# A change to a kernel

A Trainium2 kernel in Tile. Each change is traced through the code before it is run; then its result is given, and at the end why.

## The inputs

From the reference program:

~~~python
kernel_name = 'mk_decoder_postln_d1_seqx_r2_e6e1c2'
~~~

The reference program's inputs, by name, type and shape:

~~~text
x: float32 [16, 256, 512]
ctx_1024: float32 [16, 256, 512]
L0_attn_W_Iq: float32 [512, 128]
L0_attn_W_Ik: float32 [512, 128]
L0_attn_W_Iw: float32 [512, 4]
L0_attn_gate_bias: float32 [4]
L0_attn_head_bias: float32 [16]
L0_attn_W_q: float32 [512, 512]
L0_attn_W_k: float32 [512, 512]
L0_attn_W_v: float32 [512, 512]
L0_attn_W_gv: float32 [512, 512]
L0_attn_W_go: float32 [512, 512]
L0_attn_W_o: float32 [512, 512]
L0_attn_variance_ema: float32 []
L0_xattn_Wq: float32 [512, 512]
L0_xattn_Wkv: float32 [1024, 512]
L0_xattn_Wout: float32 [512, 512]
L0_xattn_lna_g: float32 [512]
L0_xattn_lna_b: float32 [512]
L0_xattn_lnb_g: float32 [32]
L0_xattn_lnb_b: float32 [32]
L0_xattn_Wqh: float32 [32, 32]
L0_xattn_bqh: float32 [32]
L0_xattn_Wkh: float32 [32, 32]
L0_xattn_bkh: float32 [32]
L0_xattn_Wvh: float32 [32, 32]
L0_xattn_bvh: float32 [32]
L0_xattn_theta: float32 []
L0_xattn_threshold: float32 []
L0_xattn_factor: float32 []
L0_xattn_temp: float32 []
L0_ffn_W_in: float32 [512, 2048]
L0_ffn_b_in: float32 [2048]
L0_ffn_W_out: float32 [2048, 512]
L0_ffn_b_out: float32 [512]
~~~

## The kernel

This version passes the check below. Parts that the changes do not touch are left out, as marked.

~~~python
import itertools
import math
from contextlib import ExitStack
import numpy as np
import concourse.bass as bass
import concourse.tile as tile
from concourse import bass_isa, mybir
from concourse.masks import make_identity
from concourse._compat import with_exitstack
F32 = mybir.dt.float32
BF16 = mybir.dt.bfloat16
I32 = mybir.dt.int32
AF = mybir.ActivationFunctionType
ALU = mybir.AluOpType
AX = mybir.AxisListType
PSUM = bass.MemoryType.PSUM
DRAM = bass.MemoryType.DRAM
P = 128
B, T, C = 16, 256, 512
NTOK = B * T
NT = NTOK // P
H, HD, IH = 16, 32, 4
HPI = H // IH
KC = C // P
W0, W1 = 128, 256
SEG = W0 + W1
SEGS = ((0, W0), (W0, W1))
ES = 16
FF = 2048
NF = FF // P
EPS = 1e-5
K_BASE, K_MIN = 256.0, 32.0
SINK = 4
MAGIC = 12582912.0
TWO23 = 8388608.0
NEG = -1.0e30
LOGIT_MIN = -87.33
FAR = 1024.0
RANK0 = 31
TWO40 = 2.0**40
SCALE = 1.0 / math.sqrt(HD)
SHORT = 64
EXP_LOW, EXP_HIGH = -87.8, 88.8
TINY = 2.0**-126
X_STEPS = (2.0**-5, 2.0**-13, 2.0**-21)
W_STEPS = (2.0**-9, 2.0**-17, 2.0**-25)
GS, GB = 8, 16
PIECES, SLOTS = 18, 5
FIRST = 6
VBUFS = 1
PLAN = """
# ... lines 52 to 57 left out
class Kernel:
    def __init__(self, ctx, tc, ap):
        self.ctx, self.tc, self.nc, self.ap = ctx, tc, tc.nc, ap
        self.n = 0
    def pool(self, name, bufs=1, space=None, stack=None):
        kw = {"space": space} if space is not None else {}
        return (stack or self.ctx).enter_context(self.tc.tile_pool(name=name, bufs=bufs, **kw))
    def t(self, pool, shape, tag, dtype=F32, bufs=None):
        self.n += 1
        return pool.tile(list(shape), dtype, tag=tag, name=f"{tag}_{self.n}", bufs=bufs)
    def constants(self):
        nc, ap = self.nc, self.ap
        cp = self.cp = self.pool("const")
        self.ident = self.t(cp, [P, P], "ident")
# ... lines 72 to 84 left out
        nc.sync.dma_start(self.swap, ap["c_swap"])
    def key_constants(self, cp, tp):
        nc = self.nc
        causal = self.t(tp, [P, SEG], "causal")
# ... lines 89 to 120 left out
    def rows(self, name, n):
        return self.ap[name].rearrange("a n -> (a n)").partition_broadcast(P)
    def two_sum(self, a, b, s, e, t):
        v = self.nc.vector
        v.tensor_add(s, a, b)
        v.tensor_sub(t, s, a)
        v.tensor_sub(e, b, t)
        v.tensor_sub(t, s, t)
        v.tensor_sub(t, a, t)
        v.tensor_add(e, e, t)
    def split(self, x, hi, lo):
        v = self.nc.vector
        v.tensor_scalar(hi.bitcast(I32), x.bitcast(I32), LOW12, None, op0=ALU.bitwise_and)
        v.tensor_sub(lo, x, hi)
# ... lines 135 to 168 left out
        p2 = tl("p2", I32)
        v.tensor_scalar(p2, k, 126.0, TWO23, op0=ALU.add, op1=ALU.mult)
# ... lines 171 to 173 left out
    def gates(self, stack):
        nc, ap = self.nc, self.ap
        v = nc.vector
        NO = NT * IH
# ... lines 178 to 192 left out
        self.sp = self.pool("sel", 2, stack=stack)
        self.ps = self.pool("ps1", 1, PSUM, stack=stack)
        self.gate_sums(lanes)
    def gate_steps(self, st, ps, c):
        nc, v = self.nc, self.nc.vector
        p1 = self.pool("g1", 1, stack=st)
        p2 = self.pool("g2", 2, stack=st)
# ... lines 200 to 224 left out
        def new_block():
            blocks.append([self.t(p1, [P, GB, P], f"bd{k}", BF16, bufs=2) for k in range(5)])
            return self.gate_blocks(blocks[-1], coef, starts[len(blocks) - 1])
        def new_parts(n):
            parts[n] = self.t(p2, [P, GS, C], "xl", BF16, bufs=3)
            return self.gate_parts(p2, ps, raw.pop(n) if n in raw else self.gate_load(p2, n), parts[n])
        parts = {}
        for step in new_parts(0):
            pass
        stack = ExitStack()
# ... lines 235 to 239 left out
        first = len(nc.cur_bb.bb.instructions)
# ... lines 241 to 272 left out
    def gate_load(self, pool, n):
        raw = self.t(pool, [P, 2 * C], "xraw", bufs=3)
        self.nc.sync.dma_start(raw, self.ap["xg"][n * P : (n + 1) * P, :])
        return raw
# ... lines 277 to 281 left out
        part = [self.t(pool, [P, C], f"wpart{k}", BF16) for k in range(4)]
# ... lines 283 to 312 left out
    def gate_parts(self, pool, ps, raw, out):
# ... lines 314 to 319 left out
        for a in range(4):
# ... lines 321 to 331 left out
            if a < 3:
                yield True
                for n in range(2):
                    self.add(res[:, n, :], self.minus, part[:, n, :], False)
    def gate_small(self, ps, blocks, place, parts, i):
        out = self.t(ps, [P, C], "small", bufs=2)
        for k in range(2, 5):
            self.mm(out, blocks[place[0]][k][:, place[1], :], parts[:, i, :], k == 2, k == 4)
        return out
    def gate_sums(self, lanes):
        nc = self.nc
        v = nc.vector
        NO = NT * IH
# ... lines 345 to 362 left out
        self.first = self.proj[0]
    def load_x(self, pool, src):
        nc = self.nc
        self.x = self.t(pool, [P, NT, C], "x")
        for b in range(B):
            eng = nc.scalar if b % 2 else nc.sync
            eng.dma_start(self.x[:, 2 * b : 2 * b + 2, :], src[b])
    def sequence(self, b):
        return self.ap["x"].rearrange("(n p) c -> p n c", p=P)[:, 2 * b : 2 * b + 2, :]
    def attention(self):
        nc, ap = self.nc, self.ap
        dram = self.pool("mid", 1, DRAM)
# ... lines 375 to 396 left out
        first = len(self.nc.cur_bb.bb.instructions)
# ... lines 398 to 462 left out
    def in_order(self, first):
        info = mybir.DependencyInfo(mybir.DependencyClass.NoSync, mybir.DependencyReason.DATA)
        engine = mybir.EngineType
        last = {}
        for ins in self.nc.cur_bb.bb.instructions[first:]:
            e = ins.engine
            if e in (engine.PE, engine.DVE, engine.Activation, engine.Pool):
                if e in last:
                    self.tc.add_manual_dep(ins, last[e], info, reason="order of the trace")
                last[e] = ins.name
    def load_weight(self, name):
        pool = self.keep if name in ("W_q", "W_k", "W_v", "W_gv") else self.wp
        w = self.W[name] = self.t(pool, [P, KC, self.ap[name].shape[1]], name)
        self.nc.scalar.dma_start(w, self.ap[name].rearrange("(c p) m -> p c m", p=P))
    def load_attention_constants(self, wp):
        nc, ap = self.nc, self.ap
        self.cos = self.t(wp, [P, T], "cos")
        self.sin = self.t(wp, [P, T], "sin")
        nc.scalar.dma_start(self.cos, ap["c_cos"])
        nc.scalar.dma_start(self.sin, ap["c_sin"])
        self.bias = self.t(wp, [P, IH], "bias")
        nc.scalar.dma_start(self.bias, self.rows("gate_bias", IH))
        ema = self.ema = self.t(wp, [P, 1], "ema")
        nc.scalar.dma_start(ema, self.rows("variance_ema", 1))
    def mm(self, out, lhsT, rhs, start=True, stop=True):
        self.nc.tensor.matmul(out, lhsT, rhs, start=start, stop=stop)
    def add(self, out, lhsT, rhs, start):
        self.nc.tensor.matmul(out, lhsT, rhs, start=start, stop=True, skip_group_check=True)
    def load_xT(self, pool, b):
        xT = self.t(pool, [P, KC, T], "xT", bufs=1)
        self.nc.sync.dma_start(xT, self.ap["xT"].rearrange("(c p) n -> p c n", p=P)[:, :, b * T : (b + 1) * T])
        return xT
    def project(self, b, begun=False):
# ... lines 496 to 499 left out
        xT = self.load_xT(self.pj, b) if b else self.xT0
        later = self.later = []
        def product(name, c):
            ps = self.t(self.ps, [P, T], "mm", bufs=2)
            for k in range(KC):
                self.mm(ps, W["W_" + name][:, k, c * P : (c + 1) * P], xT[:, k, :], k == 0, k == KC - 1)
            return ps
        def rows(name, i):
            ps = self.t(self.ps, [P, C], "mm", bufs=2)
            for k in range(KC):
                self.mm(ps, xT[:, k, i * P : (i + 1) * P], W["W_" + name][:, k, :], k == 0, k == KC - 1)
            return ps
        def copy(out, ps):
            nc.scalar.copy(out, ps)
            if later:
                later.pop(0)()
# ... lines 516 to 531 left out
                    def each(f, a, b):
                        for n in range(KC):
                            f(a[:, n, :], a[:, n, :], b[:, n, :] if len(b.shape) > 2 else b)
# ... lines 535 to 560 left out
    def logits(self, pj, b, i):
        h = slice(i * HD, (i + 1) * HD)
        ps = self.t(self.ps, [P, SEG], "w", bufs=2)
        self.mm(ps, self.neg_ident, self.unseen, True, False)
        for s, (o, w) in enumerate(SEGS):
            self.mm(ps[:, o : o + w], pj["Iq"][h, s * P : (s + 1) * P], pj["Ik"][h, 0:w], False, s == 1)
        return dict(b=b, i=i, logits=ps)
    def gated(self, sel, k):
        nc, i = self.nc, sel["i"]
        if k == 0:
            gate = sel["gate"] = self.t(self.sp, [P, SEG], "gate", bufs=2)
            nc.vector.tensor_scalar(gate, sel["logits"], self.bias[:, i : i + 1], LOGIT_MIN, op0=ALU.add, op1=ALU.max)
        gate = sel["gate"]
        if k == 1:
            nc.scalar.activation(gate, gate, AF.Exp, scale=-1.0)
        elif k == 2:
            nc.gpsimd.tensor_scalar(gate, gate, 1.0, 1.0, op0=ALU.add, op1=ALU.mult)
    def importance(self, sel, k):
# ... lines 579 to 603 left out
        else:
            sel["sorted"] = [self.t(self.sp, [P, w], f"sorted{s}") for s, (o, w) in enumerate(SEGS)]
    def scaled(self, sel, j):
        if j == 0:
            sel["vv"] = self.t(self.sp, [P, HPI, SEG], "vv", bufs=VBUFS)
        h = sel["i"] * HPI + j
        self.nc.vector.tensor_scalar(sel["vv"][:, j, :], sel["u"], self.chf[:, h : h + 1], TINY,
                          op0=ALU.mult, op1=ALU.max)
    def sort(self, sel, part, parts):
        v = self.nc.vector
        for (o, w), list_ in zip(SEGS, sel["sorted"]):
            last = min(w, self.depth) // 8
            n = last // parts
            for r in range(part * n, (part + 1) * n):
                src = (sel["u"] if r == 0 else sel["rest"])[:, o : o + w]
                top = list_[:, 8 * r : 8 * r + 8]
                v.max(top, src)
                if r + 1 < last:
                    v.match_replace(sel["rest"][:, o : o + w], top, src, -4.0)
# ... lines 623 to 626 left out
        k, r, up, seen = (self.t(self.sp, shape, n) for n in ("count", "kr", "kup", "kseen"))
# ... lines 628 to 630 left out
        g.tensor_tensor(up, r, k, op=ALU.subtract)
        g.tensor_scalar(up, up, 0.0, 1.0, op0=ALU.is_gt, op1=ALU.mult)
        g.tensor_tensor(k, r, up, op=ALU.subtract)
# ... lines 634 to 672 left out
    def compare(self, sel, j):
        if j == 0:
            sel["sign"] = self.t(self.sp, [P, HPI, SEG], "sign", BF16)
            sel["signs"] = self.t(self.sp, [P, 2, HPI], "signs")
        for s, (o, w) in enumerate(SEGS):
            self.nc.scalar.activation(sel["sign"][:, j, o : o + w], sel["vv"][:, j, o : o + w], AF.Sign,
                                      bias=sel["thr"][:, s, j : j + 1], scale=TWO40,
                                      accum_out=sel["signs"][:, s, j : j + 1])
    def limits(self, sel):
        v = self.nc.gpsimd
        sel["limit"] = self.t(self.sp, [P, 2, HPI], "limit")
        v.tensor_sub(sel["limit"], sel["signs"], sel["k"])
    def tied(self, sel, part):
        nc = self.nc
        if part == 0:
            sel["off"] = self.t(self.sp, [P, HPI, SEG], "off", BF16, bufs=1)
        ps = self.t(self.ps, [P, 2, SEG], "w", BF16, bufs=2)
        for k in range(2):
            for n in range(3):
                nc.tensor.transpose(ps[:, k, n * P : (n + 1) * P], sel["sign"][:, 2 * part + k, n * P : (n + 1) * P],
                                    self.ident_bf)
        nc.scalar.activation(sel["off"][:, 2 * part : 2 * part + 2, :], ps, AF.Square)
# ... lines 695 to 698 left out
        ps = self.t(self.ps, [P, SEG], "w", bufs=2)
# ... lines 700 to 707 left out
    def scores(self, pj, sel):
        i = sel["i"]
        ps = sel["sc"] = self.t(self.ps, [P, HPI, C], "sc", bufs=1)
        for j in range(HPI):
            self.mm(ps[:, j, 0:SEG], self.neg_ident, sel["drop"][:, j, :], True, False)
        for s, (o, w) in enumerate(SEGS):
            for j in range(HPI):
                d = slice(j * HD, (j + 1) * HD)
                self.mm(ps[:, j, o : o + w], pj["q"][d, i, s * P : (s + 1) * P], pj["k"][d, i, 0:w], False, s == 1)
    def maxima(self, sel, s):
        v = self.nc.vector
        if s == 0:
            sel["nmax"] = self.t(self.sp, [P, 2, HPI], "nmax")
        nmax = sel["nmax"]
        o, w = SEGS[s]
        v.tensor_reduce(nmax[:, s, :], sel["sc"][:, :, o : o + w], AX.X, ALU.max)
    def exponentials(self, sel, j):
        if j == 0:
            self.nc.scalar.mul(sel["nmax"], sel["nmax"], -SCALE)
            sel["p"] = self.t(self.sp, [P, HPI, SEG], "p", bufs=1)
            sel["total"] = self.t(self.sp, [P, 2, HPI], "total")
        for s, (o, w) in enumerate(SEGS):
            self.nc.scalar.activation(sel["p"][:, j, o : o + w], sel["sc"][:, j, o : o + w], AF.Exp,
                                      bias=sel["nmax"][:, s, j : j + 1], scale=SCALE,
                                      accum_out=sel["total"][:, s, j : j + 1])
    def normalise(self, sel, j):
        if j == 0:
            self.nc.vector.reciprocal(sel["total"], sel["total"])
        for s, (o, w) in enumerate(SEGS):
            part = sel["p"][:, j, o : o + w]
            self.nc.gpsimd.tensor_scalar(part, part, sel["total"][:, s, j : j + 1], 1.0, op0=ALU.mult, op1=ALU.mult)
# ... lines 739 to 750 left out
        for part in range(2):
# ... lines 752 to 761 left out
    def gather(self, pj, sel, k):
        i = sel["i"]
        if k == 0:
            sel["avs"] = self.t(self.sp, [P, T], "avs")
            self.nc.scalar.copy(sel["avs"], sel["av"])
        else:
            self.nc.gpsimd.tensor_mul(pj["av"][:, i, :], sel["avs"], pj["go"][:, i, :])
    def out_projection(self, pj, b, k):
# ... lines 770 to 773 left out
        xs, s = pj["xs"], k % 2
# ... lines 775 to 784 left out
        else:
# ... lines 786 to 788 left out
            if s:
                self.nc.sync.dma_start(self.mid[b], xs)
    def row_norm(self, pool, x):
        nc = self.nc
        st = self.t(pool, [P, 6], "ln_s")
        ag = self.t(pool, [P, 2], "ln_a")
        nc.vector.bn_stats(st, x)
        nc.vector.bn_aggr(ag, st)
        nc.vector.tensor_scalar_add(ag[:, 1:2], ag[:, 1:2], EPS)
        nc.gpsimd.tensor_tensor(ag[:, 1:2], ag[:, 1:2], self.half_neg[:, 0:1], op=ALU.pow)
        return ag
    def normalised(self, out, x, ag):
        self.nc.vector.tensor_scalar(out, x, ag[:, 0:1], ag[:, 1:2], op0=ALU.subtract, op1=ALU.mult)
    def layer_norm(self, pool, out, x):
        self.normalised(out, x, self.row_norm(pool, x))
    def cross(self):
# ... lines 805 to 807 left out
        dram = self.pool("normed", 1, DRAM)
        self.x = [self.t(dram, [P, 2, C], f"x{b}") for b in range(B)]
        with ExitStack() as st:
# ... lines 811 to 822 left out
            W = self.W
# ... lines 824 to 847 left out
                def one():
                    self.layer_norm(self.fp, x[:, n, :], x[:, n, :])
                    self.largest(2 * b + n, x[:, n, :])
                    if n:
                        nc.sync.dma_start(self.x[b][:, 1, :], x[:, 1, :])
                    else:
                        nc.vector.memset(self.xmax[0:ES, 2 * b : 2 * b + 1], 0.0)
                        nc.sync.dma_start(self.x[b][ES:P, 0, :], x[ES:P, 0, :])
                yield one
    def largest(self, n, x):
        self.nc.vector.tensor_reduce(self.xmax[:, n : n + 1], x, AX.X, ALU.max, apply_absolute_value=True)
    def load_cross_weights(self):
        chunks = lambda n: self.ap[n].rearrange("(c p) m -> p c m", p=P)
        W, sync = self.W, self.nc.sync
        sync.dma_start(self.xT0.rearrange("p c t -> p (c t)").rearrange("p (g n) -> p g n", g=2),
                       self.ap["ctx"].rearrange("(g p) n -> p g n", p=P))
        for name, src in (("W_q", chunks("Wq")), ("W_k", chunks("Wkv")[:, :, 0:C]), ("W_v", chunks("Wkv")[:, :, C:]),
                          ("W_gv", chunks("Wout"))):
            sync.dma_start(W[name], src)
    def load_cross_constants(self, wp):
        nc, ap = self.nc, self.ap
        def load(name, shape, src, eng):
            t = self.t(wp, shape, name)
            eng.dma_start(t, src)
            return t
# ... lines 873 to 906 left out
        same = self.t(self.pj, [P, KC, P], "same", bufs=1)
# ... lines 908 to 920 left out
        on, off, sc = (known[n] for n in ("t_on", "t_off", "t_sc"))
        v.tensor_scalar(on, temp, 1.0, None, op0=ALU.not_equal)
        yield
        v.scalar_tensor_tensor(on, temp, 0.0, on, op0=ALU.is_gt, op1=ALU.mult)
# ... lines 925 to 927 left out
        v.scalar_tensor_tensor(sc, on, temp, off, op0=ALU.mult, op1=ALU.add)
# ... lines 929 to 931 left out
        v.scalar_tensor_tensor(sc, on, sc, off, op0=ALU.mult, op1=ALU.add)
# ... lines 933 to 938 left out
    def cross_rope(self):
# ... lines 940 to 943 left out
        def tmp(w, dt=F32):
            nonlocal n
            n += 1
            return self.made_of[f"rp{n}"]
        inv = float(np.float32(1.0) / np.float32(220.0))
        f, hi, lo, rem = (tmp(1) for _ in range(4))
        v.tensor_scalar_mul(f, self.theta, inv)
        yield
        v.tensor_scalar(hi.bitcast(I32), f.bitcast(I32), LOW12, None, op0=ALU.bitwise_and)
        yield
        v.tensor_sub(lo, f, hi)
        yield
        v.scalar_tensor_tensor(rem, hi, -220.0, self.theta, op0=ALU.mult, op1=ALU.add)
        yield
        v.scalar_tensor_tensor(rem, lo, -220.0, rem, op0=ALU.mult, op1=ALU.add)
        yield
        v.scalar_tensor_tensor(f, rem, inv, f, op0=ALU.mult, op1=ALU.add)
# ... lines 961 to 965 left out
        yield
        v.tensor_scalar(a, a, f, None, op0=ALU.mult)
        yield
        c1 = 6.28125
        c2 = 2.0 * math.pi - c1
        v.tensor_scalar(k, a, 1.0 / (2.0 * math.pi), MAGIC, op0=ALU.mult, op1=ALU.add)
        yield
        v.tensor_scalar_add(k, k, -MAGIC)
        yield
        v.tensor_scalar(kh.bitcast(I32), k.bitcast(I32), LOW12, None, op0=ALU.bitwise_and)
        yield
        v.scalar_tensor_tensor(a, kh, -c1, a, op0=ALU.mult, op1=ALU.add)
# ... lines 978 to 983 left out
        yield
        v.tensor_scalar(a, a, 3.1415925, -3.1415925, op0=ALU.min, op1=ALU.max)
        yield
        self.sin2, self.cos2 = tmp(ES), tmp(ES)
# ... lines 988 to 991 left out
        yield
        v.tensor_tensor(r, r, a, op=ALU.min)
        yield
        v.tensor_scalar_add(r, r, math.pi / 2)
# ... lines 996 to 998 left out
    def features(self, x, tag):
        nc = self.nc
        ps = self.t(self.ps, [P, KC, P], "tp", bufs=2)
        for c in range(KC):
            nc.tensor.transpose(ps[:, c, :], x[:, c * P : (c + 1) * P], self.ident)
        out = self.t(self.fp, [P, KC, P], tag)
        nc.scalar.copy(out, ps)
        return out
    def norm_features(self, x, tag):
        nc = self.nc
        v = nc.vector
        ps = self.t(self.ps, [P, P], "mm", bufs=2)
# ... lines 1011 to 1019 left out
        ps = self.t(self.ps, [P, P], "mm", bufs=2)
        for c in range(KC):
            self.mm(ps, self.all_mean, sq[:, c, :], c == 0, c == KC - 1)
        r = self.t(self.fp, [P, P], "rf", bufs=2)
        nc.scalar.activation(r, ps, AF.Sqrt, bias=self.eps)
        v.reciprocal(r, r)
        yield True
# ... lines 1027 to 1032 left out
    def norm_heads(self, pair, between):
        nc = self.nc
        v = nc.vector
        cen = []
        for n, (x, _) in enumerate(pair):
            ps = self.t(self.ps, [P, KC, P], "mm", bufs=2)
            self.mm(ps, self.head_mean, x)
            c = self.t(self.fp, [P, KC, P], "cen", bufs=4)
            v.tensor_sub(c, x, ps)
            cen.append(c)
            yield True
        sq = []
        for n in range(2):
            s = self.t(self.fp, [P, KC, P], "sq", bufs=2)
            nc.scalar.activation(s, cen[n], AF.Square)
            sq.append(s)
        yield True
        st = self.t(self.ps, [P, 2, H], "mm", bufs=2)
        for n in range(2):
            for c in range(KC):
                self.mm(st[:, n, 4 * c : 4 * c + 4], sq[n][:, c, :], self.head_mean[:, ::HD])
        r = self.t(self.fp, [P, 2, H], "rh", bufs=2)
        v.tensor_scalar_add(r, st, EPS)
        nc.gpsimd.tensor_tensor(r, r, self.half_neg[:, 0:1].unsqueeze(2).to_broadcast([P, 2, H]), op=ALU.pow)
        yield True
        yield from between
        out = []
        for n, (_, (g, b)) in enumerate(pair):
            ps = self.t(self.ps, [P, KC, P], "mm", bufs=2)
            for c in range(KC):
                for j in range(HPI):
                    one = r[:, n, 4 * c + j : 4 * c + j + 1]
                    self.mm(ps[j * HD : (j + 1) * HD, c, :], one.to_broadcast([P, HD]), self.ident)
            o = self.t(self.fp, [P, KC, P], "nh", bufs=4)
            v.scalar_tensor_tensor(o, cen[n], g, ps, op0=ALU.mult, op1=ALU.mult)
            if n:
                v.tensor_scalar(o, o, b, 0.0, op0=ALU.add, op1=ALU.add)
            else:
                nc.scalar.activation(o, o, AF.Identity, bias=b)
            out.append(o)
            yield True
        return out
    def cross_product(self, w, x, tag, rope):
        nc = self.nc
        ps = self.t(self.ps, [P, KC, P], "mm", bufs=2)
# ... lines 1078 to 1080 left out
        out = self.t(self.fp, [P, KC, P], tag)
        nc.scalar.copy(out, ps)
        yield True
        if rope:
# ... lines 1085 to 1087 left out
            view = lambda a: a.rearrange("p c (b i) -> p (c b) i", i=ES)
            turn = lambda a: a.unsqueeze(1).to_broadcast([P, KC * 8, ES])
            nc.vector.tensor_mul(view(rot), view(ps), turn(self.sin2))
            nc.gpsimd.tensor_mul(view(out), view(out), turn(self.cos2))
            nc.gpsimd.tensor_add(out, out, rot)
            yield True
        return out
    def focus(self, sides, extra):
        extra = iter(extra)
        ends, runs = [], []
        for xq, xkv, count, tag in sides:
            part = self.t(self.fp, [P, 2], "part" + tag)
            kept = [[], []]
            runs += [self.focus_tile(f"{tag}{g}", xq[g], xkv and xkv[g], kept[g], part[:, g : g + 1])
                     for g in range(2)]
            ends.append((part, kept, count, tag))
        begun, turn, behind = [], 0, 18 // len(runs)
        while begun or runs:
            if runs and turn % behind == 0:
                begun.append(runs.pop(0))
            turn += 1
            begun = [r for r in begun if next(r, None)]
            if turn % 2:
                one = next(extra, None)
                if one:
                    one()
# ... lines 1114 to 1116 left out
    def chosen(self, part, kept, count, tag):
        v = self.nc.vector
        ps = self.t(self.ps, [P, 2], "mm", bufs=2)
        self.mm(ps, self.all_mean, part)
        diff, stop, go = (self.t(self.fp, [P, 1], n) for n in ("diff", "stop", "go"))
        v.tensor_reduce(diff, ps, AX.X, ALU.add)
        v.tensor_scalar_mul(diff, diff, C / count)
        v.scalar_tensor_tensor(stop, diff, self.factor, self.limit, op0=ALU.mult, op1=ALU.add)
# ... lines 1125 to 1127 left out
        for g in range(2):
            o = self.t(self.fp, [P, KC, P], f"{tag}{g}")
            v.tensor_scalar(o, kept[g][1], stop, None, op0=ALU.mult)
            v.scalar_tensor_tensor(o, kept[g][2], go, o, op0=ALU.mult, op1=ALU.add)
            out.append(o)
        return out
    def focus_tile(self, g, xq, xkv, kept, change):
        nc = self.nc
        v, gp = nc.vector, nc.gpsimd
        nq = yield from self.norm_features(xq() if callable(xq) else xq, f"n{g}")
        q = yield from self.cross_product(self.wq, nq, f"q{g}", True)
        if xkv is not None:
            nq = yield from self.norm_features(xkv, f"n{g}")
        k = yield from self.cross_product(self.wk, nq, f"k{g}", True)
        vv = yield from self.cross_product(self.wv, nq, f"v{g}", False)
        for it in range(3):
            lin = {}
            for name, x in (("q", q), ("k", k), ("v", vv)):
                ps = self.t(self.ps, [P, KC, P], "mm", bufs=2)
                self.mm(ps, self.bd[name], x)
                lin[name] = self.t(self.fp, [P, KC, P], "ql" if name == "q" else f"{name}{g}",
                                   bufs=2 if name == "q" else 1)
                nc.scalar.activation(lin[name], ps, AF.Identity, bias=self.lb[name])
                yield True
            k, vv = lin["k"], lin["v"]
            vt = self.t(self.fp, [P, KC, P], f"n{g}")
            def turned():
                ps = self.t(self.ps, [P, KC, P], "mm", bufs=2)
                for c in range(KC):
                    nc.tensor.transpose(ps[:, c, :], vv[:, c, :], self.ident)
                nc.scalar.copy(vt, ps)
                yield True
            qn, kn = yield from self.norm_heads(((lin["q"], self.lnb["q"]), (k, self.lnb["k"])), turned())
# ... lines 1161 to 1170 left out
            for j in range(HPI):
                m = nmax[:, j * KC : (j + 1) * KC]
                v.tensor_reduce(m, sc[j], AX.X, ALU.max)
                v.tensor_scalar_mul(m, m, -SCALE)
                for c in range(KC):
                    n = j * KC + c
                    nc.scalar.activation(p[:, n, :], sc[j][:, c, :], AF.Exp, bias=nmax[:, n : n + 1], scale=SCALE,
                                         accum_out=total[:, n : n + 1])
                yield True
            v.reciprocal(total, total)
            pT = self.t(self.fp, [P, HPI, KC, P], "pT")
            for j in range(HPI):
                sl = slice(j * KC, (j + 1) * KC)
                gp.tensor_mul(p[:, sl, :], p[:, sl, :], total[:, sl].unsqueeze(2).to_broadcast([P, KC, P]))
                ps = self.t(self.ps, [P, KC, P], "tp", bufs=2)
                for c in range(KC):
                    nc.tensor.transpose(ps[:, c, :], p[:, j * KC + c, :], self.ident)
                if j < 3:
                    v.tensor_copy(pT[:, j], ps)
                else:
                    nc.scalar.copy(pT[:, j], ps)
                yield True
            av = self.t(self.ps, [P, KC, P], "mm", bufs=2)
# ... lines 1194 to 1197 left out
            ai = self.t(self.fp, [P, KC, P], f"ai{g}{it % 2}")
            nc.scalar.copy(ai, av)
            yield True
            kept.append(ai)
            if it == 1:
                d = self.t(self.fp, [P, KC, P], "sq", bufs=2)
                v.tensor_sub(d, kept[1], kept[0])
                v.tensor_reduce(change, d.rearrange("p c t -> p (c t)"), AX.X, ALU.add, apply_absolute_value=True)
            if it < 2:
                gp.tensor_add(q, q, ai)
            yield True
    def whole(self, x, scale, top):
        v = self.nc.vector
        v.tensor_scalar(x, x, scale, MAGIC, op0=ALU.mult, op1=ALU.add)
        v.tensor_scalar(x, x, -MAGIC, top, op0=ALU.add, op1=ALU.min)
    def scales(self, amax, scale, inv, top):
        v = self.nc.vector
        v.tensor_scalar_max(amax, amax, 1e-8)
        v.reciprocal(scale, amax)
        v.tensor_scalar_mul(scale, scale, top)
        v.tensor_scalar_mul(inv, amax, 1.0 / top)
    def tensor_scales(self, pool, part, tag):
        nc = self.nc
        one, amax, scale, inv = (self.t(pool, [P, 1], tag + n) for n in ("one", "amax", "scale", "inv"))
        nc.vector.tensor_reduce(one, part, AX.X, ALU.max)
        nc.gpsimd.partition_all_reduce(amax, one, P, bass_isa.ReduceOp.max)
        self.scales(amax, scale, inv, 32767.0)
        return scale, inv
    def feed_constants(self):
        nc, ap = self.nc, self.ap
        fp = self.ff = self.pool("ffn", 1)
        self.wo = self.t(fp, [P, NF, C], "wo", BF16)
        self.wi = self.t(fp, [P, KC, FF], "wi", BF16)
        self.b_in = self.t(fp, [P, NF], "b_in")
        self.b_out = self.t(fp, [P, C], "b_out")
        nc.sync.dma_start(self.b_in, ap["b_in"])
        nc.scalar.dma_start(self.b_out, self.rows("b_out", C))
        self.magic = self.t(fp, [P, 1], "magic")
        nc.vector.memset(self.magic, MAGIC)
        self.inv_in, self.inv_out = (self.t(fp, [P, NF], n) for n in ("inv_in", "inv_out"))
        self.w_amax, self.w_scale = (self.t(fp, [P, 2 * NF], n) for n in ("w_amax", "w_scale"))
        self.xmax = self.t(fp, [P, NT + 2], "xmax")
    def ffn_weights(self):
        nc, ap = self.nc, self.ap
        v = nc.vector
        for f in range(NF):
            rows = slice(f * P, (f + 1) * P)
            for n, name in enumerate(("W_in", "W_out")):
                def one():
                    raw = self.t(self.xp, [P, C], name)
                    nc.sync.dma_start(raw, ap[name][rows, :])
                    at = slice(2 * f + n, 2 * f + n + 1)
                    amax, scale = self.w_amax[:, at], self.w_scale[:, at]
                    v.tensor_reduce(amax, raw, AX.X, ALU.max, apply_absolute_value=True)
                    self.scales(amax, scale, (self.inv_out if n else self.inv_in)[:, f : f + 1], 127.0)
                    self.whole(raw, scale, 127.0)
                    v.tensor_scalar_max(self.wo[:, f, :] if n else raw, raw, -128.0)
                    if n == 0:
                        pt = self.t(self.ps, [P, KC, P], "mm", bufs=2)
                        for c in range(KC):
                            nc.tensor.transpose(pt[:, c, :], raw[:, c * P : (c + 1) * P], self.ident)
                        nc.scalar.copy(self.wi[:, :, rows], pt)
                yield one
    def ffn(self, out):
        nc, ap = self.nc, self.ap
        v = nc.vector
        TB = 4
        NB = NT // TB
        wi, wo, b_in, b_out, magic, inv_in, inv_out = (
            self.wi, self.wo, self.b_in, self.b_out, self.magic, self.inv_in, self.inv_out)
        with ExitStack() as st:
            fp = self.pool("ffn2", 1, stack=st)
            dram = self.pool("spill", 1, DRAM, stack=st)
            p3 = self.pool("down", 3, stack=st)
            xs, xi = self.tensor_scales(fp, self.xmax, "x")
            v.tensor_scalar(inv_in, inv_in, xi, None, op0=ALU.mult)
            hmax = self.t(fp, [P, NB * NF], "hmax")
            spilled = []
            with ExitStack() as s2:
                p2 = self.pool("up", 2, stack=s2)
                ps = self.pool("ps3", 3, PSUM, stack=s2)
                for b in range(NB):
                    xb = self.t(p2, [P, TB, C], "xb")
                    for n in range(0, TB, 2):
                        nc.sync.dma_start(xb[:, n : n + 2, :], self.x[(b * TB + n) // 2])
                    xT = self.t(p2, [P, 2, KC, TB * P], "xT", BF16)
                    for n in range(TB):
                        xq = self.t(p2, [P, C], "xq")
                        v.tensor_scalar(xq, xb[:, n, :], xs, MAGIC, op0=ALU.mult, op1=ALU.add)
                        v.tensor_scalar(xq, xq, -MAGIC, 32767.0, op0=ALU.add, op1=ALU.min)
                        pt = self.t(ps, [P, KC, P], "tp")
                        for c in range(KC):
                            nc.tensor.transpose(pt[:, c, :], xq[:, c * P : (c + 1) * P], self.ident)
                        hi, lo = (xT[:, k, :, n * P : (n + 1) * P] for k in range(2))
                        nc.scalar.copy(hi, pt)
                        v.scalar_tensor_tensor(lo, pt, -32768.0, hi, op0=ALU.max, op1=ALU.subtract)
                    sp = self.t(dram, [P, NF, TB * P], f"h{b}")
                    spilled.append(sp)
                    for f in range(NF):
                        ph = self.t(ps, [P, TB * P], "up")
                        for c in range(KC):
                            for k in range(2):
                                self.mm(ph, wi[:, c, f * P : (f + 1) * P], xT[:, k, c, :],
                                        c + k == 0, c + k == KC)
                        h = self.t(p2, [P, TB * P], "h", bufs=4)
                        nc.scalar.activation(h, ph, AF.Gelu, bias=b_in[:, f : f + 1], scale=inv_in[:, f : f + 1])
                        n = b * NF + f
                        v.tensor_reduce(hmax[:, n : n + 1], h, AX.X, ALU.max, apply_absolute_value=True)
                        (nc.sync if f % 2 else nc.gpsimd).dma_start(sp[:, f, :], h)
            hs, hi = self.tensor_scales(fp, hmax, "h")
            v.tensor_scalar(inv_out, inv_out, hi, None, op0=ALU.mult)
            with ExitStack() as s2:
                p2, ps = p3, self.pool("ps4", 2, PSUM, stack=s2)
                for b in range(NB):
                    xb = self.t(p2, [P, TB, C], "xb", bufs=2)
                    for n in range(0, TB, 2):
                        nc.scalar.dma_start(xb[:, n : n + 2, :], self.x[(b * TB + n) // 2])
                    pd = [self.t(ps, [P, C], f"down{n}") for n in range(TB)]
                    Q = 4
                    for f0 in range(0, NF, Q):
                        h = self.t(p2, [P, Q, TB * P], "hq")
                        (nc.sync if (f0 // Q) % 2 else nc.scalar).dma_start(h, spilled[b][:, f0 : f0 + Q, :])
                        nc.scalar.activation(h, h, AF.Identity, bias=magic, scale=hs)
                        v.tensor_scalar(h, h, -MAGIC, 32767.0, op0=ALU.add, op1=ALU.min)
                        for f in range(Q):
                            v.tensor_scalar(h[:, f, :], h[:, f, :], -32768.0, inv_out[:, f0 + f : f0 + f + 1],
                                            op0=ALU.max, op1=ALU.mult)
                        part = [self.t(p2, [P, Q, TB * P], f"part{k}", BF16, bufs=2) for k in range(3)]
                        nc.scalar.copy(part[0], h)
                        v.tensor_sub(h, h, part[0])
                        nc.scalar.copy(part[1], h)
                        v.tensor_sub(part[2], h, part[1])
                        for n in range(TB):
                            for f in range(Q):
                                for k in range(3):
                                    self.mm(pd[n], part[k][:, f, n * P : (n + 1) * P], wo[:, f0 + f, :],
                                            f0 + f + k == 0, f0 + f + k == NF + 1)
                    for n in range(TB):
                        xs = xb[:, n, :]
                        y = self.t(p2, [P, C], "y")
                        v.tensor_add(y, pd[n], b_out)
                        nc.gpsimd.tensor_add(y, y, xs)
                        self.layer_norm(p2, y, y)
                        nc.sync.dma_start(out[(b * TB + n) * P : (b * TB + n + 1) * P, :], y)
def rope_tables():
    dim = HD
    f = np.float32
    ext = 131072 / 4096
    scaled = f(10000.0 * ext ** (dim / (dim - 2)))
    idx = np.arange(0, dim, 2, dtype=f) / f(dim)
    inv = f(1.0) / scaled ** idx
    extra = f(1.0) / f(10000.0) ** idx
    wave = f(2.0 * math.pi) / extra
    ramp = np.clip((wave - f(1.0)) / f(31.0), f(0.0), f(1.0))
    scale = f(1.0) + f(31.0) * ramp
    fr = np.arange(T, dtype=f)[:, None] / scale[None, :] * inv[None, :]
    emb = np.concatenate([fr, fr], axis=1)[:, ::2]
    pair = (np.arange(P) % HD) // 2
    a = np.ascontiguousarray(emb[:, pair].T)
    sign = np.where(np.arange(P) % 2, f(1.0), f(-1.0)).reshape(P, 1)
    return np.cos(a).astype(f), sign * np.sin(a).astype(f)
def swap_matrix():
    m = np.zeros((P, P), np.float32)
    i = np.arange(0, P, 2)
    m[i + 1, i] = -1.0
    m[i, i + 1] = 1.0
    return m
def base_frequencies():
    mel = 2595.0 * np.log10(1.0 + 4000.0 / 200.0)
    lin = np.linspace(0.0, mel, HD // 2)
    fb = (200.0 * (10.0 ** (lin / 2595.0) - 1.0) / 1000.0).astype(np.float32)
    return np.ascontiguousarray(fb[(np.arange(P) % HD) // 2].reshape(P, 1))
@with_exitstack
def kernel_body(ctx, tc, ap, out):
    k = Kernel(ctx, tc, ap)
    k.constants()
    k.keep = k.pool("keep", 1)
    with ExitStack() as st:
        k.wp = k.pool("w1", 1, stack=st)
        k.gates(st)
        k.attention()
    k.cross()
    k.ffn(out)
def gate_tokens(x):
    a = x.reshape(8, C, C // 32, 4, 2, 4)
    return a.transpose(2, 3, 0, 5, 4, 1).reshape(C // 32 * P, 2 * C)
def gate_rows(w):
    a = w.reshape(C // 4, 4, IH).transpose(1, 0, 2).reshape(4, C)
    return np.tile(a, (P // 4, 1))
def layout(inputs):
# ... lines 1388 to 1392 left out
    per_head = lambda v: np.tile(v, P // HD).reshape(P, 1)
    def blocks(w):
        m = np.zeros((P, P), w.dtype)
        for i in range(0, P, HD):
            m[i : i + HD, i : i + HD] = w.T
        return m
    r = {"x": a["x"].reshape(NTOK, C), "xT": a["x"].reshape(NTOK, C).T,
         "xg": gate_tokens(a["x"].reshape(NTOK, C)), "wg": gate_rows(attn("W_Iw")), "ctx": a["ctx_1024"][:, :ES].reshape(B * ES, C)}
    for n in ("W_Iq", "W_Ik", "W_q", "W_k", "W_v", "W_gv", "W_go", "W_o"):
# ... lines 1402 to 1415 left out
    r["W_in"], r["W_out"] = ffn("W_in").T, ffn("W_out")
    r["b_in"], r["b_out"] = ffn("b_in").reshape(NF, P).T, row(ffn("b_out"))
    r["c_swap"], r["c_fb"] = swap_matrix(), base_frequencies()
    r["c_cos"], r["c_sin"] = rope_tables()
    return {n: np.ascontiguousarray(v) for n, v in r.items()}
def kernel(**inputs):
# ... lines 1422 to 1425 left out
    for n, a in layout(inputs).items():
        arrays[f"in_{n}_dram"] = a
        ap[n] = nc.dram_tensor(f"in_{n}_dram", a.shape, mybir.dt.from_np(a.dtype), kind="ExternalInput").ap()
    out = nc.dram_tensor("out_0_dram", (NTOK, C), F32, kind="ExternalOutput").ap()
# ... lines 1430 to 1434 left out
~~~

## The check

Each version is built for the chip and then run in the instruction-level simulator with its race detector on. The run must end, and the outputs must be finite and agree with the reference within bounds. A version can fail by a data race, a semaphore race, a deadlock, NaN or inf, wrong values, a read of memory that it has not written, or a refusal by the build. The simulator fills memory that was never written with NaN and refuses most reads of bytes that still belong to an earlier tile. Tile gives a tile its slot at its first write; tiles of one tag take their slots in the order in which the code first writes them, while other ready work may be reordered; a deadlock over slots is found when the kernel is built.

## Change 1, to the kernel above

~~~diff
--- before.py
+++ after.py
@@ -1263,82 +1263,153 @@
         v = nc.vector
         TB = 4
         NB = NT // TB
-        wi, wo, b_in, b_out, magic, inv_in, inv_out = (
-            self.wi, self.wo, self.b_in, self.b_out, self.magic, self.inv_in, self.inv_out)
+        inv_in, inv_out = self.inv_in, self.inv_out
         with ExitStack() as st:
             fp = self.pool("ffn2", 1, stack=st)
-            dram = self.pool("spill", 1, DRAM, stack=st)
             p3 = self.pool("down", 3, stack=st)
             xs, xi = self.tensor_scales(fp, self.xmax, "x")
             v.tensor_scalar(inv_in, inv_in, xi, None, op0=ALU.mult)
             hmax = self.t(fp, [P, NB * NF], "hmax")
-            spilled = []
             with ExitStack() as s2:
-                p2 = self.pool("up", 2, stack=s2)
-                ps = self.pool("ps3", 3, PSUM, stack=s2)
-                for b in range(NB):
-                    xb = self.t(p2, [P, TB, C], "xb")
-                    for n in range(0, TB, 2):
-                        nc.sync.dma_start(xb[:, n : n + 2, :], self.x[(b * TB + n) // 2])
-                    xT = self.t(p2, [P, 2, KC, TB * P], "xT", BF16)
-                    for n in range(TB):
-                        xq = self.t(p2, [P, C], "xq")
-                        v.tensor_scalar(xq, xb[:, n, :], xs, MAGIC, op0=ALU.mult, op1=ALU.add)
-                        v.tensor_scalar(xq, xq, -MAGIC, 32767.0, op0=ALU.add, op1=ALU.min)
-                        pt = self.t(ps, [P, KC, P], "tp")
-                        for c in range(KC):
-                            nc.tensor.transpose(pt[:, c, :], xq[:, c * P : (c + 1) * P], self.ident)
-                        hi, lo = (xT[:, k, :, n * P : (n + 1) * P] for k in range(2))
-                        nc.scalar.copy(hi, pt)
-                        v.scalar_tensor_tensor(lo, pt, -32768.0, hi, op0=ALU.max, op1=ALU.subtract)
-                    sp = self.t(dram, [P, NF, TB * P], f"h{b}")
-                    spilled.append(sp)
-                    for f in range(NF):
-                        ph = self.t(ps, [P, TB * P], "up")
-                        for c in range(KC):
-                            for k in range(2):
-                                self.mm(ph, wi[:, c, f * P : (f + 1) * P], xT[:, k, c, :],
-                                        c + k == 0, c + k == KC)
-                        h = self.t(p2, [P, TB * P], "h", bufs=4)
-                        nc.scalar.activation(h, ph, AF.Gelu, bias=b_in[:, f : f + 1], scale=inv_in[:, f : f + 1])
-                        n = b * NF + f
-                        v.tensor_reduce(hmax[:, n : n + 1], h, AX.X, ALU.max, apply_absolute_value=True)
-                        (nc.sync if f % 2 else nc.gpsimd).dma_start(sp[:, f, :], h)
+                self.ffn_up(self.pool("up", 2, stack=s2), self.pool("ps3", 3, PSUM, stack=s2),
+                            self.pool("spill", 1, DRAM, stack=st), TB, NB, xs, hmax)
             hs, hi = self.tensor_scales(fp, hmax, "h")
             v.tensor_scalar(inv_out, inv_out, hi, None, op0=ALU.mult)
             with ExitStack() as s2:
-                p2, ps = p3, self.pool("ps4", 2, PSUM, stack=s2)
-                for b in range(NB):
-                    xb = self.t(p2, [P, TB, C], "xb", bufs=2)
-                    for n in range(0, TB, 2):
-                        nc.scalar.dma_start(xb[:, n : n + 2, :], self.x[(b * TB + n) // 2])
-                    pd = [self.t(ps, [P, C], f"down{n}") for n in range(TB)]
-                    Q = 4
-                    for f0 in range(0, NF, Q):
-                        h = self.t(p2, [P, Q, TB * P], "hq")
-                        (nc.sync if (f0 // Q) % 2 else nc.scalar).dma_start(h, spilled[b][:, f0 : f0 + Q, :])
-                        nc.scalar.activation(h, h, AF.Identity, bias=magic, scale=hs)
-                        v.tensor_scalar(h, h, -MAGIC, 32767.0, op0=ALU.add, op1=ALU.min)
-                        for f in range(Q):
-                            v.tensor_scalar(h[:, f, :], h[:, f, :], -32768.0, inv_out[:, f0 + f : f0 + f + 1],
-                                            op0=ALU.max, op1=ALU.mult)
-                        part = [self.t(p2, [P, Q, TB * P], f"part{k}", BF16, bufs=2) for k in range(3)]
-                        nc.scalar.copy(part[0], h)
-                        v.tensor_sub(h, h, part[0])
-                        nc.scalar.copy(part[1], h)
-                        v.tensor_sub(part[2], h, part[1])
-                        for n in range(TB):
-                            for f in range(Q):
-                                for k in range(3):
-                                    self.mm(pd[n], part[k][:, f, n * P : (n + 1) * P], wo[:, f0 + f, :],
-                                            f0 + f + k == 0, f0 + f + k == NF + 1)
-                    for n in range(TB):
-                        xs = xb[:, n, :]
-                        y = self.t(p2, [P, C], "y")
-                        v.tensor_add(y, pd[n], b_out)
-                        nc.gpsimd.tensor_add(y, y, xs)
-                        self.layer_norm(p2, y, y)
-                        nc.sync.dma_start(out[(b * TB + n) * P : (b * TB + n + 1) * P, :], y)
+                self.ffn_down(p3, self.pool("ps4", 2, PSUM, stack=s2), TB, NB, hs, out)
+    def ffn_up(self, pool, ps, dram, TB, NB, xs, hmax):
+        nc = self.nc
+        v = nc.vector
+        xb, xT, xq, pt = {}, {}, {}, {}
+        self.spilled = []
+        def load(b):
+            xb[b] = self.t(pool, [P, TB, C], "xb")
+            for n in range(0, TB, 2):
+                nc.sync.dma_start(xb[b][:, n : n + 2, :], self.x[(b * TB + n) // 2])
+        def quantise(b, n):
+            q = xq[b, n] = self.t(pool, [P, C], "xq")
+            v.tensor_scalar(q, xb[b][:, n, :], xs, MAGIC, op0=ALU.mult, op1=ALU.add)
+            v.tensor_scalar(q, q, -MAGIC, 32767.0, op0=ALU.add, op1=ALU.min)
+        def turn(b, n):
+            if n == 0:
+                xT[b] = self.t(pool, [P, 2, KC, TB * P], "xT", BF16)
+            p = pt[b, n] = self.t(ps, [P, KC, P], "tp")
+            for c in range(KC):
+                nc.tensor.transpose(p[:, c, :], xq[b, n][:, c * P : (c + 1) * P], self.ident)
+        def parts(b, n):
+            hi, lo = (xT[b][:, k, :, n * P : (n + 1) * P] for k in range(2))
+            nc.scalar.copy(hi, pt[b, n])
+            v.scalar_tensor_tensor(lo, pt[b, n], -32768.0, hi, op0=ALU.max, op1=ALU.subtract)
+        load(0)
+        first = len(nc.cur_bb.bb.instructions)
+        for n in range(TB):
+            for f in (quantise, turn, parts):
+                f(0, n)
+        for b in range(NB):
+            sp = self.t(dram, [P, NF, TB * P], f"h{b}")
+            self.spilled.append(sp)
+            for f in range(NF):
+                ahead, at = divmod(f - 1, 3)
+                ahead = ahead if b + 1 < NB and 0 <= ahead < TB else None
+                if f == 0 and b + 1 < NB:
+                    load(b + 1)
+                if ahead is not None and at == 1:
+                    turn(b + 1, ahead)
+                ph = self.t(ps, [P, TB * P], "up")
+                for c in range(KC):
+                    for k in range(2):
+                        self.mm(ph, self.wi[:, c, f * P : (f + 1) * P], xT[b][:, k, c, :],
+                                c + k == 0, c + k == KC)
+                if ahead is not None and at == 1:
+                    parts(b + 1, ahead)
+                h = self.t(pool, [P, TB * P], "h", bufs=4)
+                nc.scalar.activation(h, ph, AF.Gelu, bias=self.b_in[:, f : f + 1], scale=self.inv_in[:, f : f + 1])
+                n = b * NF + f
+                if ahead is not None and at == 0:
+                    quantise(b + 1, ahead)
+                v.tensor_reduce(hmax[:, n : n + 1], h, AX.X, ALU.max, apply_absolute_value=True)
+                (nc.sync if f % 2 else nc.gpsimd).dma_start(sp[:, f, :], h)
+        self.in_order(first)
+    def ffn_down(self, pool, ps, TB, NB, hs, out):
+        nc = self.nc
+        v = nc.vector
+        Q = 4
+        chunks = [(b, f0) for b in range(NB) for f0 in range(0, NF, Q)]
+        hq, part, xb, pd, y, ag = {}, {}, {}, {}, {}, {}
+        def load(i):
+            if i >= len(chunks):
+                return
+            b, f0 = chunks[i]
+            hq[i] = self.t(pool, [P, Q, TB * P], "hq")
+            (nc.sync if i % 2 else nc.scalar).dma_start(hq[i], self.spilled[b][:, f0 : f0 + Q, :])
+        def rounded(i):
+            if i < len(chunks):
+                nc.scalar.activation(hq[i], hq[i], AF.Identity, bias=self.magic, scale=hs)
+        def limited(i):
+            if i < len(chunks):
+                v.tensor_scalar(hq[i], hq[i], -MAGIC, 32767.0, op0=ALU.add, op1=ALU.min)
+        def scaled(i):
+            if i < len(chunks):
+                f0 = chunks[i][1]
+                for f in range(Q):
+                    v.tensor_scalar(hq[i][:, f, :], hq[i][:, f, :], -32768.0, self.inv_out[:, f0 + f : f0 + f + 1],
+                                    op0=ALU.max, op1=ALU.mult)
+        def split(i, k):
+            if i >= len(chunks):
+                return
+            if k == 0:
+                part[i] = [self.t(pool, [P, Q, TB * P], f"part{n}", BF16, bufs=2) for n in range(3)]
+            if k % 2 == 0:
+                nc.scalar.copy(part[i][k // 2], hq[i])
+            else:
+                v.tensor_sub(hq[i] if k == 1 else part[i][2], hq[i], part[i][k // 2])
+        def summed(b, n):
+            y[b, n] = self.t(pool, [P, C], "y")
+            v.tensor_add(y[b, n], pd[b][n], self.b_out)
+            nc.gpsimd.tensor_add(y[b, n], y[b, n], xb[b][:, n, :])
+        def measured(b, n):
+            ag[b, n] = self.row_norm(pool, y[b, n])
+        def stored(b, n):
+            self.normalised(y[b, n], y[b, n], ag[b, n])
+            nc.sync.dma_start(out[(b * TB + n) * P : (b * TB + n + 1) * P, :], y[b, n])
+        tiles = [(b, n) for b in range(NB) for n in range(TB)]
+        def behind(i):
+            for f, late in ((stored, 2), (measured, 1), (summed, 0)):
+                if 0 <= i - TB - late < len(tiles):
+                    f(*tiles[i - TB - late])
+        for i in range(3):
+            load(i)
+        first = len(nc.cur_bb.bb.instructions)
+        for i in range(2):
+            rounded(i)
+            limited(i)
+            scaled(i)
+        for k in range(4):
+            split(0, k)
+        for i, (b, f0) in enumerate(chunks):
+            if f0 == 0:
+                pd[b] = [self.t(ps, [P, C], f"down{n}") for n in range(TB)]
+            for n in range(TB):
+                for f in range(Q):
+                    for k in range(3):
+                        self.mm(pd[b][n], part[i][k][:, f, n * P : (n + 1) * P], self.wo[:, f0 + f, :],
+                                f0 + f + k == 0, f0 + f + k == NF + 1)
+            split(i + 1, 0)
+            behind(i)
+            split(i + 1, 1)
+            rounded(i + 2)
+            split(i + 1, 2)
+            limited(i + 2)
+            split(i + 1, 3)
+            scaled(i + 2)
+            load(i + 3)
+            if f0 == 0:
+                xb[b] = self.t(pool, [P, TB, C], "xb", bufs=2)
+                for n in range(0, TB, 2):
+                    nc.sync.dma_start(xb[b][:, n : n + 2, :], self.x[(b * TB + n) // 2])
+        for i in range(len(chunks), len(chunks) + TB + 2):
+            behind(i)
+        self.in_order(first)
 def rope_tables():
     dim = HD
     f = np.float32
~~~

### Trace

1. The diff, hunk by hunk.
- `ffn`: drops the aliases for `wi`, `wo`, `b_in`, `b_out`, `magic`. The "spill" DRAM pool is now opened on `st` after "up" and "ps3". The two loops become calls.
- `ffn_up`: tags `xb`, `xT`, `xq`, `h` (SBUF), `tp`, `up` (PSUM) and `h{b}` (DRAM). Block b+1 is quantised and transposed inside block b's f-loop, then `in_order(first)` runs.
- `ffn_down`: tags `hq`, `part0..2`, `xb`, `y`, `ln_s`, `ln_a`, `down0..3`. It is a software pipeline over 32 chunks, with the epilogue delayed by `behind`. The `xb` loads move from scalar to sync, and `in_order(first)` runs at the end.

2. Pool order. Does opening "spill" on the outer stack after the inner pools break a nesting rule? At the close of `s2`, "ps3" and "up" go while "spill" stays open. `attention` does the like: `dram = self.pool("mid", 1, DRAM)` goes on `self.ctx` while "w1" is open on `st`, and "w1" closes first in `kernel_body`. DRAM pools take no SBUF or PSUM room. "down" is still opened before "up". Closed by that passing nesting.

3. Space. "up": xb 2×8 KiB, xT 2×8 KiB, xq 2×2 KiB, h 4×2 KiB, as before. "down": hq 3×8, parts 3×2×4, xb 2×8, y 3×2 KiB and small statistics, with unchanged tags and counts. PSUM: tp 3 plus up 3 is 6 banks, then down0..3 × 2 is 8 banks, all of the 8 that the Trainium skill's PSUM page gives. No growth.

4. `ffn_up` index runs. `divmod(f - 1, 3)`: f=0 gives (-1,2), so `ahead` is None. f=1 gives (0,0), so `quantise(b+1,0)`. f=2 gives (0,1), so turn and parts. f=4,5 do tile 1, f=7,8 tile 2, f=10,11 tile 3. f=13 gives ahead=4, rejected by `ahead < TB`. All four tiles of `xT[b+1]` are therefore written at f=11 of block b, before block b+1's first matmul. For b=7, `b + 1 < NB` is false, so nothing is built ahead. Block 0 is filled by the prologue. The `xb[b+1]` load is traced at f=0, before `quantise` at f=1.

5. Slots in `ffn_up` under `in_order`. The pinned order can turn a forward wait into a cycle, so each tag's re-use is safe if it follows the old tile's last access in the trace.
- `xT[b+1]` is first written by `nc.scalar.copy(hi, ...)` at f=2 of block b. The slot's old owner `xT[b-1]` was last read by block b-1's f=15 matmuls. Backward.
- `xb[b+1]` re-uses `xb[b-1]`, last read by `quantise(b-1,3)` at f=10 of block b-2 (in the prologue for b=1). Backward.
- `xq`: the tile two earlier was read by its `turn`, three f-steps after its own turn's predecessor; at f=7 `quantise(·,2)` needs the turn at f=2. Backward.
- `tp`, 3 slots: each is read by `parts` in the same f. Backward.
- `up`, 3 slots: ph f needs the Gelu of f-3. `h`, 4 slots: h f needs the reduce and store of f-4. Backward.
Within one f: PE does turn then matmuls; ACT does the copy of `parts` then Gelu; DVE does `lo`, or quantise, then the reduce. `lo` waits for `hi` on ACT, which waits only for the transposes. No cycle.

6. Accumulation flags. Up: start only at c=0,k=0; stop at c+k==4, met only at c=3,k=1. `turn` stands between matmul groups, not inside one, and writes another bank, so no `first_mm` clears a partial sum of `up`. Down: start at f0+f+k==0, once; stop at 17, met only at f=15,k=2. The four pd groups stay open across chunks, but each has its own 2 KiB bank, which is the zero region that the Trainium skill's PSUM page states for one `first_mm`.

7. `ffn_down` chunk chain. `split` with k=0..3: part0←hq; hq←hq−part[0]; part1←hq; part2←hq−part[3//2=1]. This equals the old code. Before it come `rounded`, `limited`, `scaled`: chunks 0 and 1 in the prologue, chunk i+2 in iteration i. At i=0 chunk 2 was preloaded; at i=1 chunk 3 was loaded at the end of i=0; at i=29 chunk 31 was loaded at the end of i=28. At i=30 and 31 the guards return. `split(i+1)` at i=0 uses chunk 1, already scaled.

8. Could `load(i+3)` on the scalar queue block ACT for ever? It takes the slot of `hq[i]`. That tile's last access is `split(i,3)`, in iteration i-1 (the prologue for i=0). It is earlier in the trace on DVE, and all that this DVE op needs is earlier in the trace too. Closed. The load's source is named by `self.spilled[b][:, f0 : f0 + Q, :]`, written by four traced stores in `ffn_up`.

9. `part[i+1]` has 2 slots and replaces `part[i-1]`, last read by matmuls of iteration i-1. The matmuls of iteration i read `part[i]`, made in iteration i-1. No circular wait.

10. Epilogue. Tile t=4b+n is summed at i=t+4, measured at t+5, stored at t+6. `pd[0][0]` finishes at i=3 and is read at i=4; `pd[0][3]` is read at i=7, and `pd[2]` takes those banks at i=8. `xb[b]` is loaded at the end of i=4b and read at 4b+4..4b+7; `xb[b+2]` is loaded at the end of 4b+8. `y[t]`, 3 slots, first written at i=t+4, replaces `y[t-3]`, stored at i=t+3. `ag[t]` lives from t+5 to t+6 in 3 slots. The tail `range(32, 38)` gives summed t=28..31 at 32..35 and stored t=31 at 37. All 32 output tiles are written, each once.

11. Is any new operand illegal? `nc.gpsimd.tensor_add(y, y, xb)` touches SBUF only; `pd` is read by `v.tensor_add` with one PSUM input; `lo` reads one PSUM tensor. The xb and y transfers on sync are plain fp32 copies. Names: `self.wi`, `self.wo`, `self.b_in`, `self.b_out`, `self.magic`, `self.inv_in`, `self.inv_out` are set in `feed_constants`; `inv_in` and `inv_out` are scaled in place before the calls that read them.

12. Do the DMAs left unpinned on sync create a race? Tile derives waits from tile accesses: the store of `y` follows `normalised`, the xb load follows the release of the old xb. `in_order` adds only edges to earlier instructions, so the trace order itself satisfies every edge and slot. Synchronisation is not removed.

13. Weighing. No step left a fault. The arithmetic and its order per output are unchanged. The riskiest new access is the pinned re-use of the eight `down` banks at i=4b+8. It is closed by `behind`, which reads `pd[b][3]` at i=4b+7. The `hq` reload on the ACT queue is closed by `split(i,3)` falling one iteration earlier. The forecast is that the version passes, with a small remainder for a slot deadlock under the pinned order.

Verdict before the run: it passes the check (chance of passing: 91 in 100).

### Result

The version passed the check. It also gave the right result on a Trainium2 chip.

## Why change 1 passed

A near version deadlocked:

~~~text
DeadlockException: Deadlock detected!
Tile xb_7820_47410 (needed by I-47411, InstDMACopy from kernel.py::1346) is waiting for a slot of tag 'xb' of pool 'down' (bufs=2); all of that tag's slots are held by xb_7777_46983, xb_7795_47139.
If the tiles on a line above must be live at the same time, raise bufs= for their tag or give some of them another tag.
  line 1501, in kernel: with tile.TileContext(nc) as tc:
~~~

From that version to this one:

~~~diff
--- before.py
+++ after.py
@@ -1341,8 +1341,4 @@
                 return
             b, f0 = chunks[i]
-            if f0 == 0:
-                xb[b] = self.t(pool, [P, TB, C], "xb", bufs=2)
-                for n in range(0, TB, 2):
-                    nc.scalar.dma_start(xb[b][:, n : n + 2, :], self.x[(b * TB + n) // 2])
             hq[i] = self.t(pool, [P, Q, TB * P], "hq")
             (nc.sync if i % 2 else nc.scalar).dma_start(hq[i], self.spilled[b][:, f0 : f0 + Q, :])
@@ -1408,4 +1404,8 @@
             scaled(i + 2)
             load(i + 3)
+            if f0 == 0:
+                xb[b] = self.t(pool, [P, TB, C], "xb", bufs=2)
+                for n in range(0, TB, 2):
+                    nc.sync.dma_start(xb[b][:, n : n + 2, :], self.x[(b * TB + n) // 2])
         for i in range(len(chunks), len(chunks) + TB + 2):
             behind(i)
~~~

The easiest place to break is the "down" pool's tag `xb`, with two slots, under a trace order that `in_order` pins per engine. `summed` runs late: tile t=4b+n is added at iteration t+4, so `xb[b]` is read at 4b+4 to 4b+7. The passing code writes `xb[b]` under `if f0 == 0:` after `behind(i)`, at the end of iteration 4b. Its slot's old owner `xb[b-2]` was last read at 4b-1, so the wait points backward.

The near version placed the load inside `load`, reached through `load(i + 3)`, so `xb[b]` was first written at the end of iteration 4b-3. There `xb[b-2]` was still owed reads at 4b-2 and 4b-1. For b=2 that is iteration 5, with `xb[0]` unread for tiles 2 and 3 until 6 and 7. The message fits: a third `xb` of pool 'down' waits while two tiles hold both slots, and by the diff's line numbers its line 1346 is that `nc.scalar.dma_start`. The tile numbers come from `self.n`; counted through the calls, `xb[1]` is 18 tiles after `xb[0]` and `xb[2]` is 25 after that, which are 7777, 7795 and 7820.

That DMA was also issued by `nc.scalar`, and `in_order` pins Activation instructions, so later ACT work stood behind it. For b=2 that work includes the copy of `split(7, 0)`; `split(7, 1)` on DVE needs it, and `summed` for tile 3 comes after `split(7, 1)` in the pinned DVE order, so `xb[0]` is never released. The fix changed both place and queue; either alone was not run. The deciding rule, a slot freed only after the old tile's last read, comes from the code's counts and the message.

The trace in hindsight. The forecast was right. Step 10 decided it: load at the end of 4b, `xb[b+2]` at the end of 4b+8, last read of `xb[b]` at 4b+7; these recount correctly.

Step 12 is false in reasoning: "so the trace order itself satisfies every edge and slot". Edges to earlier instructions do not settle slots; the near version used the same `in_order` and still deadlocked. Slots hold here only by the counts of steps 5 and 8 to 10.

Step 13 named the `down` banks as riskiest and the `hq` reload beside them, and did not name `xb`; the near run shows that `xb` deadlocks with its load three iterations earlier on the ACT queue. At its printed place `xb` has no less slack than the `down` banks: its slot is re-used at the end of iteration 4b+8, theirs at the start of it. Step 2 leaned on the partly printed `attention`. The result settles the slot-deadlock doubt and the pool nesting; the chip run is a separate right result.

To carry over. When a pipelined rewrite pins the trace order and delays a tile's readers, check for each tag that every new first write is traced after the last read of the tile whose slot it takes, particularly for a load issued on a pinned engine's queue.
